# A change to a kernel

A Trainium2 kernel in raw Bass for eight cores. Each change is traced through the code before it is run; then its result is given, and at the end why.

## The inputs

From the reference program:

~~~python
kernel_name = 'mk_prb_d1_jaxref_2048_74f4a0'
def setup_inputs(seed: int = 0):
    np.random.seed(seed)
    _w = jnp.asarray
    def _L0_attn_setup():
        import jax, jax.numpy as jnp
        import numpy as np
        EPS = 1.1920929e-07
        def _rms(x):
            return x * jax.lax.rsqrt(jnp.mean(x * x, axis=-1, keepdims=True) + EPS)
        key = jax.random.key(seed)
        k0, k1, k2, k3 = jax.random.split(key, 4)
        B, S, D, DFF = (4, 2048, 2048, 8192)
        x = jax.random.normal(k0, (B, S, D), dtype=jnp.float32)
        w_qkv = jax.random.normal(k1, (3 * D, D), dtype=jnp.float32) * 0.02
        w_swiglu = jax.random.normal(k2, (2 * DFF, D), dtype=jnp.float32) * 0.02
        w_out = jax.random.normal(k3, (D, DFF), dtype=jnp.float32) * 0.02
        return {'x': x, 'w_qkv': w_qkv, 'w_swiglu': w_swiglu, 'w_out': w_out}
    _L0_attn_in = _L0_attn_setup()
    def _L0_ffn_setup():
        import jax, jax.numpy as jnp
        import numpy as np
        HIDDEN = 2048
        INTER = 8192
        SCALE = 64.0
        def fwht(x):
            orig_shape = x.shape
            n = orig_shape[-1]
            x = x.reshape(-1, n)
            h = 1
            while h < n:
                x = x.reshape(-1, n // (2 * h), 2, h)
                a, b = (x[:, :, 0, :], x[:, :, 1, :])
                x = jnp.stack([a + b, a - b], axis=2).reshape(-1, n)
                h *= 2
            return (x / jnp.sqrt(jnp.asarray(n, x.dtype))).reshape(orig_shape)
        key = jax.random.key(seed)
        ks = jax.random.split(key, 8)
        inp = jax.random.normal(ks[0], (4, 2048, HIDDEN), dtype=jnp.float32)
        SU_ug = jnp.where(jax.random.bernoulli(ks[1], 0.5, (HIDDEN,)), 1.0, -1.0).astype(jnp.float32)
        SU_dp = jnp.where(jax.random.bernoulli(ks[2], 0.5, (INTER,)), 1.0, -1.0).astype(jnp.float32)
        Wscale_ug = jax.random.uniform(ks[3], (2 * INTER,), jnp.float32, 0.5, 1.5)
        Wscale_dp = jax.random.uniform(ks[4], (HIDDEN,), jnp.float32, 0.5, 1.5)
        W_up = jax.random.normal(ks[5], (INTER, HIDDEN), dtype=jnp.float32) * 0.02
        W_gate = jax.random.normal(ks[6], (INTER, HIDDEN), dtype=jnp.float32) * 0.02
        W_down = jax.random.normal(ks[7], (HIDDEN, INTER), dtype=jnp.float32) * 0.02
        return {'input': inp, 'SU_ug': SU_ug, 'SU_dp': SU_dp, 'Wscale_ug': Wscale_ug, 'Wscale_dp': Wscale_dp, 'W_up': W_up, 'W_gate': W_gate, 'W_down': W_down}
    _L0_ffn_in = _L0_ffn_setup()
    _d = {
        "L0_attn_x": _L0_attn_in["x"],
        "L0_attn_w_qkv": _L0_attn_in["w_qkv"],
        "L0_attn_w_swiglu": _L0_attn_in["w_swiglu"],
        "L0_attn_w_out": _L0_attn_in["w_out"],
        "L0_ffn_SU_ug": _L0_ffn_in["SU_ug"],
        "L0_ffn_SU_dp": _L0_ffn_in["SU_dp"],
        "L0_ffn_Wscale_ug": _L0_ffn_in["Wscale_ug"],
        "L0_ffn_Wscale_dp": _L0_ffn_in["Wscale_dp"],
        "L0_ffn_W_up": _L0_ffn_in["W_up"],
        "L0_ffn_W_gate": _L0_ffn_in["W_gate"],
        "L0_ffn_W_down": _L0_ffn_in["W_down"],
    }
    _x0 = _d["L0_attn_x"]
    _d["L0_attn_x"] = jax.random.normal(jax.random.fold_in(jax.random.key(seed), 1), (2, 8192, 2048), dtype=_x0.dtype)
    del _x0
    return _d
~~~

## The kernel

This version passes the check below. Parts that the changes do not touch are left out, as marked.

~~~python
import numpy as np
import ml_dtypes
import concourse.bass as bass
import concourse.mybir as mybir
from contextlib import ExitStack
from concourse.bass_utils import run_bass_kernel_spmd
F32 = mybir.dt.float32
BF16 = mybir.dt.bfloat16
AF = mybir.ActivationFunctionType
ALU = mybir.AluOpType
D = 2048
T = 2048
NT = 4
TTK = 512
KCH = 16
NB = 48
NO = 16
EPS_RMS = 1.1920929e-07
EPS_LN = 1e-5
C1 = float(1.0 / (64.0 * np.sqrt(2048.0)))
C2 = float(1.0 / (64.0 * np.sqrt(8192.0)))
KB = 1024
def _had(n):
    h = np.array([[1.0]], np.float32)
    while h.shape[0] < n:
        h = np.block([[h, h], [h, -h]])
    return h
class Prog:
    def __init__(self, nc, es):
        self.nc = nc
        self.es = es
        ap = lambda *a, **k: nc.dram_tensor(*a, **k).ap()
        inp, mid = "ExternalInput", "Internal"
# ... lines 34 to 46 left out
        self.wscdp2 = ap("wscdp2", [128, 16], F32, kind=inp)
        self.su_dp2 = ap("su_dp2", [128, 64], F32, kind=inp)
        self.h128in = ap("h128in", [128, 128], BF16, kind=inp)
        self.out_fm = ap("out_fm", [D, T], F32, kind="ExternalOutput")
        self.mrow_sp = ap("mrow_sp", [NB, 128], F32, kind=mid)
        self.rows_sp = ap("rows_sp", [5, T], F32, kind=mid)
        self.xq_sp = ap("xq_sp", [NT, 128, KCH, TTK], BF16, kind=mid)
        self.r_sp = ap("r_sp", [NT, 128, KCH * TTK], BF16, kind=mid)
        self.y_sp = ap("y_sp", [NT, 128, KCH * TTK], BF16, kind=mid)
# ... lines 56 to 58 left out
        self.wdm_sp = ap("wdm_sp", [16, 128, 64 * 128], F32, kind=mid)
        self.wdh_sp = ap("wdh_sp", [16, 128, 64 * 128], BF16, kind=mid)
        sb = lambda *a: es.enter_context(nc.sbuf_tensor(*a))
# ... lines 62 to 73 left out
        self.bank = [es.enter_context(nc.psum_tensor(f"bank{i}", [128, TTK], F32)) for i in range(8)]
    def place(self, name, off, shape, dt):
        return self.nc.alloc_sbuf_tensor_at(name, shape, dt, offset=self.base + int(off))
    def at(self, name, kb, shape, dt):
        return self.place(name, (128 + kb) * KB, shape, dt)
    def sem(self, name):
        return self.es.enter_context(self.nc.semaphore(name))
    def sems(self, name, n):
        return [self.sem(f"{name}{i}") for i in range(n)]
    def w0(self, kc, c0, n):
        return self.big[:, kc * 2048 + c0:kc * 2048 + c0 + n]
    def w1(self, kc, c0, n):
        return self.big[:, 32768 + kc * 2048 + c0:32768 + kc * 2048 + c0 + n]
class Foreign:
    def __init__(self, g):
        self.g = g
        s = g.sem
        self.c_in = g.sems("f_c_in", 8)
        self.c_dv = s("f_c_dv")
        self.w_in = g.sems("f_w_in", 8)
        self.fm_in, self.tm_in = g.sems("f_fm_in", 5), g.sems("f_tm_in", 2)
        self.st_dv, self.sm_ac = s("f_st_dv"), s("f_sm_ac")
        self.mr_st, self.mb_in = s("f_mr_st"), s("f_mb_in")
        self.cen_dv = s("f_cen_dv")
        self.k_pe, self.sq_ac, self.sg_ac, self.e_ac = s("f_k_pe"), s("f_sq_ac"), s("f_sg_ac"), s("f_e_ac")
        self.v_pe, self.v_dv, self.a_dv, self.aw_dv = s("f_v_pe"), s("f_v_dv"), s("f_a_dv"), s("f_aw_dv")
        self.otm_in, self.ofm_in = s("o_tm_in"), s("o_fm_in")
        self.os_dv, self.os_ac, self.ov_dv = s("o_os_dv"), s("o_os_ac"), s("o_ov_dv")
        self.orow_st, self.obc_in = s("o_row_st"), s("o_bc_in")
        self.oxq_dv, self.oxq_st = s("o_xq_dv"), s("o_xq_st")
        self.rx_in, self.rx_dv, self.rx_st = g.sems("o_rx_in", 2), s("o_rx_dv"), g.sems("o_rx_st", 2)
        at = g.at
        self.xt = [at(f"f_xt{i}", 4 * i, [128, D], BF16) for i in range(2)]
        self.bco = at("f_bco", 8, [128, 512], F32)
        self.ot = [at(f"f_ot{i}", 10 + 2 * i, [128, TTK], F32) for i in range(2)]
        self.mbc = [at(f"f_mbc{i}", 14 + 0.5 * i, [128, 128], F32) for i in range(3)]
        self.acc_w = at("f_acc_w", 16, [128, D], F32)
        self.acc_kv = at("f_acc_kv", 24, [128, D], F32)
        self.xc = [at(f"f_xc{i}", 32 + 4 * i, [128, D], BF16) for i in range(5)]
# ... lines 113 to 118 left out
        self.os = at("f_os", 73.5, [128, 16], F32)
# ... lines 120 to 123 left out
        self.sudp = at("f_sudp", 74.75, [128, 64], F32)
        self.ps_k = g.bank[0:4]
        self.ps_v = g.bank[4:6]
    def sm(self, b, k, n=1):
        c = 16 * (b % 4) + k
        return self.smt[:, c:c + n]
    @staticmethod
    def own_first(b):
        return (b - 3) // 2 if b >= 3 and b % 2 == 1 and (b - 3) // 2 < NO else None
    @staticmethod
    def own_second(b):
        return (b - 4) // 2 if b >= 4 and b % 2 == 0 and (b - 4) // 2 < NO else None
# ... lines 136 to 176 left out
                q.dma_start(out=self.xo[:, :], in_=g.xo_fm[o]).then_inc(self.ofm_in, 16)
    def sync(self, s):
        g = self.g
        def mean_row(b):
            s.wait_ge(self.st_dv, 4 * b + 2)
            s.dma_start(out=g.mrow_sp[b:b + 1, :].rearrange("r t -> t r"),
                        in_=self.sm(b, 0)).then_inc(self.mr_st, 16)
            s.wait_ge(self.mr_st, 16 * (b + 1))
            if b >= 3:
                s.wait_ge(self.cen_dv, b - 2)
            s.dma_start(out=self.mbc[b % 3][:, :],
                        in_=g.mrow_sp[b].partition_broadcast(128)).then_inc(self.mb_in, 16)
        def rx_load(o, i):
            n = 4 * o + i
            if n >= 2:
                s.wait_ge(self.rx_st[n % 2], 16 * (n // 2))
            s.dma_start(out=self.rx[n % 2][:, :], in_=g.xo_fm[o][:, 512 * i:512 * i + 512]
                        ).then_inc(self.rx_in[n % 2], 16)
        mean_row(0)
        mean_row(1)
        s.dma_start(out=g.h128sb[:, :], in_=g.h128in[:, :]).then_inc(self.c_in[0], 16)
        s.dma_start(out=g.cmsk[:, :], in_=g.cmask[:, :]).then_inc(self.c_in[1], 16)
        s.dma_start(out=self.sudp[:, :], in_=g.su_dp2[:, :]).then_inc(self.c_in[2], 16)
        s.dma_start(out=g.suug[:, :], in_=g.su_ug2[:, :]).then_inc(self.c_in[3], 16)
        s.dma_start(out=self.tu[:, :], in_=g.wscu2[:, :]).then_inc(self.c_in[4], 16)
        s.dma_start(out=self.tg[:, :], in_=g.wscg2[:, :]).then_inc(self.c_in[5], 16)
        s.dma_start(out=self.td[:, :], in_=g.wscdp2[:, :]).then_inc(self.c_in[6], 16)
        for b in range(NB):
            if b + 2 < NB:
                mean_row(b + 2)
            o = self.own_first(b)
            if o is not None:
                rx_load(o, 0)
                rx_load(o, 1)
                s.wait_ge(self.ov_dv, 4 * (o + 1))
                s.dma_start(out=g.rows_sp[:, 128 * o:128 * o + 128].rearrange("r t -> t r"),
                            in_=self.os[:, 6:11], allow_slow_non_contiguous=True).then_inc(self.orow_st, 16)
                s.wait_ge(self.orow_st, 16 * (o + 1))
                s.dma_start(out=self.bco[:, :].rearrange("p (r t) -> p r t", r=4),
                            in_=g.rows_sp[0:4, 128 * o:128 * o + 128].partition_broadcast(128)
                            ).then_inc(self.obc_in, 16)
            o = self.own_second(b)
            if o is not None:
                s.wait_ge(self.oxq_dv, 8 * (o + 1))
                s.dma_start(out=g.xq_sp[o // 4][:, :, 128 * (o % 4):128 * (o % 4) + 128],
                            in_=self.xo[:, :].rearrange("p (k t) -> p k t", k=KCH)
                            ).then_inc(self.oxq_st, 16)
                for i in range(4):
                    n = 4 * o + i
                    s.wait_ge(self.rx_dv, 2 * (n + 1))
                    s.dma_start(out=g.res_sp[4 * i:4 * i + 4, :, 128 * o:128 * o + 128].rearrange(
                        "c p t -> p c t"),
                        in_=self.rx[n % 2][:, :].rearrange("p (c t) -> p c t", c=4)
                        ).then_inc(self.rx_st[n % 2], 16)
                    if i < 2:
                        rx_load(o, i + 2)
    def tensor(self, pe):
        g = self.g
        def keys(b):
            pe.wait_ge(self.cen_dv, b + 1)
            for c in range(4):
                if b == 0:
                    pe.wait_ge(self.w_in[c], 16)
                else:
                    pe.wait_ge(self.e_ac, 4 * (b - 1) + c + 1)
                for kc in range(KCH):
                    m = pe.matmul(self.ps_k[c][:, :], self.xc[b % 5][:, 128 * kc:128 * kc + 128],
                                  g.w0(kc, 512 * c, 512), start=(kc == 0), stop=(kc == KCH - 1))
                m.then_inc(self.k_pe, 1)
        def values(b):
            for c in range(4):
                n = 4 * b + c
                if b == 0:
                    pe.wait_ge(self.w_in[4 + c], 16)
                if n >= 2:
                    pe.wait_ge(self.v_dv, n - 1)
                for kc in range(KCH):
                    m = pe.matmul(self.ps_v[n % 2][:, :], self.xc[b % 5][:, 128 * kc:128 * kc + 128],
                                  g.w1(kc, 512 * c, 512), start=(kc == 0), stop=(kc == KCH - 1))
                m.then_inc(self.v_pe, 1)
        for b in range(NB):
            keys(b)
            if b >= 1:
                values(b - 1)
        values(NB - 1)
    def scalar(self, s):
        g = self.g
        def scale(b):
            s.wait_ge(self.st_dv, 4 * b + 3)
            s.activation(self.sm(b, 4), self.sm(b, 2), AF.Ln).then_inc(self.sm_ac, 1)
            s.wait_ge(self.sm_ac, 2 * b + 1)
            s.activation(self.sm(b, 5), self.sm(b, 4), AF.Exp, scale=-0.5).then_inc(self.sm_ac, 1)
        def own_scale(o):
            a = 5 * o
            s.wait_ge(self.os_dv, 4 * (o + 1))
            if o >= 1:
                s.wait_ge(self.orow_st, 16 * o)
            s.activation(self.os[:, 4:5], self.os[:, 2:3], AF.Ln).then_inc(self.os_ac, 1)
            s.activation(self.os[:, 5:6], self.os[:, 3:4], AF.Ln).then_inc(self.os_ac, 1)
            s.wait_ge(self.os_ac, a + 2)
            s.activation(self.os[:, 6:7], self.os[:, 4:5], AF.Exp, scale=-0.5).then_inc(self.os_ac, 1)
            s.activation(self.os[:, 11:12], self.os[:, 5:6], AF.Exp, scale=-0.5).then_inc(self.os_ac, 1)
            s.activation(self.os[:, 12:13], self.os[:, 4:5], AF.Exp, scale=0.5).then_inc(self.os_ac, 1)
        def square(b, c):
            s.wait_ge(self.k_pe, 4 * b + c + 1)
            if b or c:
                s.wait_ge(self.sq_ac, 4 * b + c)
            s.activation(self.junk[:, :], self.ps_k[c][:, :], AF.Square,
                         accum_out=self.sm(b, 6 + c)).then_inc(self.sq_ac, 1)
        scale(0)
        scale(1)
        for b in range(NB):
            square(b, 0)
            square(b, 1)
            if b + 2 < NB:
                scale(b + 2)
            square(b, 2)
            o = self.own_first(b)
            if o is not None:
                own_scale(o)
            square(b, 3)
            s.wait_ge(self.sq_ac, 4 * (b + 1))
            s.activation(self.junk[:, 0:4], self.sm(b, 6, 4), AF.Copy,
                         accum_out=self.sm(b, 10)).then_inc(self.sg_ac, 1)
            s.wait_ge(self.sg_ac, 3 * b + 1)
            s.activation(self.sm(b, 11), self.sm(b, 10), AF.Ln, scale=1.0 / D,
                         bias=self.sm(b, 3)).then_inc(self.sg_ac, 1)
            s.wait_ge(self.sg_ac, 3 * b + 2)
            s.activation(self.sm(b, 12), self.sm(b, 11), AF.Exp, scale=-0.5).then_inc(self.sg_ac, 1)
            s.wait_ge(self.sg_ac, 3 * b + 3)
            if b == 0:
                s.wait_ge(self.c_in[1], 16)
            if b >= 3:
                s.wait_ge(self.v_dv, 4 * (b - 2))
                s.wait_ge(self.aw_dv, b - 2)
            for c in range(4):
                s.activation(self.w[b % 3][:, 512 * c:512 * c + 512], self.ps_k[c][:, :], AF.Exp,
                             scale=self.sm(b, 12), bias=g.cmsk[:, b // 16:b // 16 + 1]
                             ).then_inc(self.e_ac, 1)
    def vector(self, v):
        g = self.g
        def stats(b):
            v.wait_ge(self.tm_in[b % 2], 16 * (b // 2 + 1))
            for c in range(4):
                m = v.bn_stats(self.bn[:, 6 * c:6 * c + 6], self.xt[b % 2][:, 512 * c:512 * c + 512])
            m.then_inc(self.st_dv, 1)
            v.wait_ge(self.st_dv, 4 * b + 1)
            if b >= 4:
                v.wait_ge(self.mr_st, 16 * (b - 3))
            v.bn_aggr(self.sm(b, 0, 2), self.bn[:, 0:24]).then_inc(self.st_dv, 1)
            v.wait_ge(self.st_dv, 4 * b + 2)
            v.tensor_scalar(self.sm(b, 2), self.sm(b, 1), 1.0 + EPS_RMS, EPS_RMS * EPS_LN,
                            ALU.mult, ALU.add).then_inc(self.st_dv, 1)
            v.wait_ge(self.st_dv, 4 * b + 3)
            v.tensor_single_scalar(self.sm(b, 3), self.sm(b, 2), EPS_RMS, ALU.mult
                                   ).then_inc(self.st_dv, 1)
        def centre(b):
            v.wait_ge(self.mb_in, 16 * (b + 1))
            v.wait_ge(self.fm_in[b % 5], 16 * (b // 5 + 1))
            x = self.xc[b % 5][:, :].rearrange("p (k t) -> p k t", k=KCH)
            v.tensor_sub(x, x, self.mbc[b % 3][:, :].unsqueeze(1).to_broadcast([128, KCH, 128])
                         ).then_inc(self.cen_dv, 1)
        def own_stats(o):
            v.wait_ge(self.otm_in, 16 * (o + 1))
            for c in range(4):
                m = v.bn_stats(self.bn[:, 24 + 6 * c:30 + 6 * c], self.xo[:, 512 * c:512 * c + 512])
            m.then_inc(self.os_dv, 1)
            v.wait_ge(self.os_dv, 4 * o + 1)
            v.bn_aggr(self.os[:, 0:2], self.bn[:, 24:48]).then_inc(self.os_dv, 1)
            v.wait_ge(self.os_dv, 4 * o + 2)
            v.tensor_scalar(self.os[:, 2:3], self.os[:, 1:2], 1.0 + EPS_RMS, EPS_RMS * EPS_LN,
                            ALU.mult, ALU.add).then_inc(self.os_dv, 1)
            v.tensor_single_scalar(self.os[:, 3:4], self.os[:, 1:2], EPS_LN, ALU.add
                                   ).then_inc(self.os_dv, 1)
        def own_rows(o):
            v.wait_ge(self.os_ac, 5 * (o + 1))
            v.tensor_mul(self.os[:, 7:8], self.os[:, 0:1], self.os[:, 6:7]).then_inc(self.ov_dv, 1)
            v.tensor_single_scalar(self.os[:, 8:9], self.os[:, 11:12], 1.0, ALU.add
                                   ).then_inc(self.ov_dv, 1)
            v.tensor_mul(self.os[:, 9:10], self.os[:, 0:1], self.os[:, 11:12]).then_inc(self.ov_dv, 1)
            v.scalar_tensor_tensor(self.os[:, 10:11], self.os[:, 11:12], C1, self.os[:, 12:13],
                                   ALU.mult, ALU.mult).then_inc(self.ov_dv, 1)
        def bcast(r):
            return self.bco[:, 128 * r:128 * r + 128].unsqueeze(1).to_broadcast([128, 4, 128])
        def own_xq(o):
            v.wait_ge(self.ofm_in, 16 * (o + 1))
            v.wait_ge(self.obc_in, 16 * (o + 1))
            for i in range(4):
                n = 4 * o + i
                x = self.xo[:, 512 * i:512 * i + 512].rearrange("p (k t) -> p k t", k=4)
                t = self.ot[i % 2][:, :].rearrange("p (k t) -> p k t", k=4)
                v.tensor_mul(t, x, bcast(0)).then_inc(self.oxq_dv, 1)
                v.wait_ge(self.oxq_dv, 2 * n + 1)
                v.tensor_sub(x, t, bcast(1)).then_inc(self.oxq_dv, 1)
        def own_res(o, i):
            n = 4 * o + i
            v.wait_ge(self.rx_in[n % 2], 16 * (n // 2 + 1))
            x = self.rx[n % 2][:, :].rearrange("p (k t) -> p k t", k=4)
            v.tensor_mul(x, x, bcast(2)).then_inc(self.rx_dv, 1)
            v.wait_ge(self.rx_dv, 2 * n + 1)
            v.tensor_sub(x, x, bcast(3)).then_inc(self.rx_dv, 1)
        def consts():
            v.memset(g.onesm[:, :], 1.0)
# ... lines 380 to 410 left out
            else:
                v.tensor_add(self.acc_w[:, :], self.acc_w[:, :], self.w[b % 3][:, :]
                             ).then_inc(self.aw_dv, 1)
        stats(0)
        stats(1)
        centre(0)
        for b in range(NB + 1):
# ... lines 418 to 437 left out
def gk(t, j):
    return 32 * t + j
def gv(t, j):
    return 32 * t + 16 + j
def gq(t, j):
    return 128 + 16 * t + j
def early(j):
    return (j + 1) * 5 // 8
# ... lines 446 to 458 left out
        at = g.at
        self.slot = [at(f"w_slot{i}", 16 * i, [128, KCH * TTK], BF16) for i in range(2)]
        self.kb = at("w_kb", 32, [128, KCH * TTK], BF16)
# ... lines 462 to 474 left out
        self.ps_s = g.bank[6]
        self.ps_c = g.bank[7]
    @staticmethod
    def sl(t, i):
        return t[:, i * TTK:(i + 1) * TTK]
    def xq(self, t):
        return self.slot[0] if t == 0 else self.xa[(t - 1) % 2]
    def yt(self, t):
        return self.slot[1 - t]
# ... lines 484 to 489 left out
    def sync(self, s):
        g, f = self.g, self.f
        def tile(t, dst, sem):
            s.dma_start(out=dst[:, :], in_=g.xq_sp[t].rearrange("p k t -> p (k t)")).then_inc(sem, 16)
        def r_store(t, j):
            n = 16 * t + j
            s.wait_ge(self.r_dv, n + 1)
            s.dma_start(out=self.sl(g.r_sp[t], j), in_=self.rb[j % 2][:, :]).then_inc(self.r_st[j % 2], 16)
        s.wait_ge(f.oxq_st, 16 * NO)
        s.wait_ge(f.rx_st[0], 16 * 2 * NO)
        s.wait_ge(f.rx_st[1], 16 * 2 * NO)
        s.wait_ge(f.st_dv, 4 * NB)
        s.wait_ge(f.cen_dv, NB)
        tile(0, self.slot[0], self.xq_in[0])
        s.wait_ge(self.cr_pe, 32)
        tile(1, self.slot[1], self.xq_in[1])
        for t in range(NT):
            for j in range(10):
                r_store(t, j)
            s.wait_ge(self.c_pe, gv(t, 15) + 1)
            if t < 2:
                tile(t + 2, self.slot[t], self.xq_in[t])
            elif t == 2:
                tile(0, self.slot[0], self.xq_in[0])
            else:
                tile(1, self.xa[0], self.xq_in[2])
                tile(2, self.xa[1], self.xq_in[3])
            for j in range(10, KCH):
                r_store(t, j)
        s.wait_ge(self.r_st[0], 16 * 32)
        s.wait_ge(self.r_st[1], 16 * 32)
        for t in range(NT):
            if t >= 1:
                s.wait_ge(self.y_dv, 16 * t)
            s.dma_start(out=self.rt[:, :], in_=g.r_sp[t]).then_inc(self.r_in, 16)
            if t == 1:
                s.wait_ge(self.c_pe, gq(1, 15) + 1)
                tile(3, self.xa[0], self.xq_in[2])
            if t == 2:
                for j in range(KCH):
                    self.y_store(s, 2, j)
# ... lines 531 to 610 left out
    def scalar(self, s):
        f = self.f
        def leave(n, group, dst):
            s.wait_ge(self.c_pe, group + 1)
            s.copy(dst, self.ps_a[n % 3][:, :]).then_inc(self.cp_ac, 1)
            if n >= 2:
                s.wait_ge(self.s_pe, n - 1)
            s.activation(self.sqb[n % 2][:, :], self.ps_a[n % 3][:, :], AF.Square).then_inc(self.sq_ac, 1)
        def ratio(t, j):
            n = 16 * t + j
            s.wait_ge(self.sc_dv, 2 * (n + 1))
            s.copy(self.g.carry[:, j:j + 1], self.wc[n % 2][:, TTK - 1:TTK]).then_inc(self.rc_ac, 1)
            s.copy(self.g.carry[:, 16 + j:17 + j], self.kvc[n % 2][:, TTK - 1:TTK]).then_inc(self.rc_ac, 1)
            s.wait_ge(self.rc_ac, 4 * n + 1)
            s.activation(self.wc[n % 2][:, :], self.wc[n % 2][:, :], AF.Ln,
                         bias=self.g.eps[:, 1:2]).then_inc(self.rc_ac, 1)
            s.wait_ge(self.rc_ac, 4 * n + 3)
            s.activation(self.wc[n % 2][:, :], self.wc[n % 2][:, :], AF.Exp, scale=-1.0
                         ).then_inc(self.rc_ac, 1)
        def weight(t, j):
            n = 16 * t + j
            s.wait_ge(self.ks_dv, n + 1)
            s.activation(self.sl(self.kb, j), self.tmp[n % 2][:, :], AF.Exp).then_inc(self.x_ac, 1)
        for t in range(NT):
            for j in range(KCH):
                n = 16 * t + j
                if t >= 1:
                    s.wait_ge(self.sc_dv, 2 * (16 * (t - 1) + j + 1))
                else:
                    s.wait_ge(f.v_pe, 4 * NB)
                leave(n, gk(t, j), self.sl(self.kb, j))
                if t >= 1 and j < 6:
                    ratio(t - 1, 10 + j)
            self.sigma(s, t)
            weight(t, 0)
            for j in range(KCH):
                if j + 1 < KCH:
                    weight(t, j + 1)
                for i in range(early(j - 1) if j else 0, early(j)):
                    ratio(t, i)
        for t in range(NT):
            for j in range(KCH):
                n = 64 + 16 * t + j
                if t == 0:
                    if j == 0:
                        s.wait_ge(self.c_pe, gv(3, 15) + 1)
                else:
                    if j == 0:
                        self.sigma(s, 4 + t - 1)
                    s.wait_ge(self.z_dv, 16 * (t - 1) + j + 1)
                leave(n, gq(t, j), self.sl(self.kq, j))
                if t == 0 and j < 6:
                    ratio(3, 10 + j)
                if t >= 1 and j < 8:
                    self.act_sigmoid(s, 16 * (t - 1) + 2 * j)
                    self.act_sigmoid(s, 16 * (t - 1) + 2 * j + 1)
# ... lines 667 to 689 left out
    def vector(self, v):
        g = self.g
        def scaled(t, j):
            n = 16 * t + j
            if j == 0:
                v.wait_ge(self.sg_ac, 2 * (t + 1))
                v.wait_ge(self.cp_ac, 16 * (t + 1))
            if n >= 2:
                v.wait_ge(self.x_ac, n - 1)
            v.tensor_mul(self.tmp[n % 2][:, :], self.sl(self.kb, j), self.sig[:, :]).then_inc(self.ks_dv, 1)
        def value(t, j):
            n = 16 * t + j
            v.wait_ge(self.x_ac, n + 1)
            v.wait_ge(self.c_pe, gv(t, j) + 1)
            if n >= 8:
                v.wait_ge(self.sc_dv, 2 * (n - 7))
            v.tensor_mul(self.sl(self.wvr, n % 8), self.ps_v[n % 3][:, :], self.sl(self.kb, j)
                         ).then_inc(self.wv_dv, 1)
        def running(t, j):
            n = 16 * t + j
            if t >= 1:
                v.wait_ge(self.rc_ac, 4 * (n - 16) + 2)
            if n >= 2:
                v.wait_ge(self.r_dv, n - 1)
            w, wv = self.sl(self.kb, j), self.sl(self.wvr, n % 8)
            v.tensor_tensor_scan(self.wc[n % 2][:, :], w, w, g.carry[:, j:j + 1], ALU.add, ALU.bypass
                                 ).then_inc(self.sc_dv, 1)
            v.wait_ge(self.wv_dv, n + 1)
            v.tensor_tensor_scan(self.kvc[n % 2][:, :], wv, wv, g.carry[:, 16 + j:17 + j], ALU.add,
                                 ALU.bypass).then_inc(self.sc_dv, 1)
        def ratio(t, j):
            n = 16 * t + j
            v.wait_ge(self.rc_ac, 4 * (n + 1))
            if n >= 2:
                v.wait_ge(self.r_st[j % 2], 16 * (n // 2))
            v.tensor_mul(self.rb[j % 2][:, :], self.kvc[n % 2][:, :], self.wc[n % 2][:, :]
                         ).then_inc(self.r_dv, 1)
        v.wait_ge(self.cr_pe, 32)
        v.tensor_copy(g.carry[:, :], self.ps_c[:, 0:32]).then_inc(self.cr_dv, 1)
        v.wait_ge(self.cr_dv, 1)
        for t in range(NT):
            scaled(t, 0)
            for j in range(KCH):
                if j + 1 < KCH:
                    scaled(t, j + 1)
                value(t, j)
                for i in range(early(j - 1) if j else 0, early(j)):
                    running(t, i)
                    if i >= 1:
                        ratio(t, i - 1)
            for i in range(10, KCH):
                running(t, i)
                ratio(t, i - 1)
            ratio(t, KCH - 1)
        for t in range(1, NT):
            for j in range(8):
                self.query(v, t - 1, 2 * j)
                self.query(v, t - 1, 2 * j + 1)
                self.result(v, t - 1, 2 * j)
                self.result(v, t - 1, 2 * j + 1)
NSLOT = 768
NPIECE = 128
RING = 5
NXH = 32
XO = 18
WO = XO + 3 * NXH + 3
def unit_done(n):
    m = n - WO
    if not 0 <= m < 3 * NPIECE or m % 3 == 0:
        return None
    return 2 * (m // 3) + m % 3 - 1
# ... lines 761 to 763 left out
def slot_of(n):
    r, m = divmod(n, 192)
    if m < 128:
        return 2 * r, r % 2, m
    return 2 * r + 1, r % 2, m - 128
class Ffn:
    def __init__(self, g, own):
# ... lines 771 to 775 left out
        self.sg_ac, self.mid_dv = s("ff_sg_ac"), s("ff_mid_dv")
        self.b_in, self.ob_dv, self.ob_st = g.sems("ff_b_in", 2), s("ff_ob_dv"), g.sems("ff_ob_st", 2)
        self.xh_in, self.xh_dv, self.xh_pe, self.xh_st = s("xh_in"), s("xh_dv"), s("xh_pe"), s("xh_st")
        self.wm_st, self.wd_in, self.wd_dv = s("ff_wm_st"), g.sems("ff_wd_in", 3), s("ff_wd_dv")
        self.wd_pe, self.wd_ac, self.wd_st = s("ff_wd_pe"), s("ff_wd_ac"), s("ff_wd_st")
        at = g.at
        self.ring = [at(f"ff_ring{i}", kb, [128, 2048], BF16) for i, kb in enumerate((52, 56, 60, 64, 48))]
        self.sg = [at(f"ff_sg{i}", 32 + 2 * i, [128, TTK], F32) for i in range(2)]
        self.ob = [at(f"ff_ob{i}", 36 + 2 * i, [128, TTK], F32) for i in range(2)]
        self.wx = [at(f"ff_wx{i}", kb, [128, 1024], F32) for i, kb in enumerate((40, 44, 68))]
        self.wb = [at(f"ff_wb{i}", 72 + 2 * i, [128, 1024], BF16) for i in range(2)]
        self.we = at("ff_we", 76, [128, 1024], BF16)
        self.s0 = at("ff_s0", 76, [128, 128], F32)
# ... lines 789 to 791 left out
        self.ps_h = [g.bank[3], g.bank[6]]
    def mid(self, k, t):
        return self.g.big[:, k * 1024 + t * TTK:k * 1024 + (t + 1) * TTK]
    def actt(self, k, t):
        return self.own.slot[1 - t][:, k * TTK:(k + 1) * TTK]
# ... lines 797 to 800 left out
    def nout(st, oc, t):
        return 32 * (st // 2) + 2 * oc + t
# ... lines 803 to 820 left out
    def sync(self, s):
# ... lines 822 to 825 left out
        def base_load(m):
            st, oc, t = 2 * (m // 32) + 1, (m % 32) // 2, m % 2
            tt = 2 * (m // 32 % 2) + t
            if m >= 2:
                s.wait_ge(self.ob_st[t], 16 * (m // 2))
            src = g.res_sp if st < 4 else g.proj_sp
            s.dma_start(out=self.ob[t][:, :], in_=src[oc][:, tt * TTK:(tt + 1) * TTK]).then_inc(self.b_in[t], 16)
        def store(m):
            st, oc, t = 2 * (m // 32) + 1, (m % 32) // 2, m % 2
# ... lines 835 to 839 left out
        def unit_load(u):
            src = g.wdT[u] if u < NPIECE else g.wdm_sp[(u - NPIECE) // 8][
                :, 1024 * (u % 8):1024 * (u % 8) + 1024]
            s.dma_start(out=self.wx[2 * u % 3][:, :], in_=src).then_inc(self.wd_in[2 * u % 3], 16)
        def xh_load(x):
            tt, pc = divmod(x, 8)
            if x >= 1:
                s.wait_ge(self.xh_pe, 2 * x)
            s.dma_start(out=self.wb[0][:, :].rearrange("p (k t) -> p k t", k=KCH),
                        in_=g.xq_sp[tt][:, :, 64 * pc:64 * pc + 64]).then_inc(self.xh_in, 16)
            if x >= 2:
                s.wait_ge(self.xh_dv, 11 * (x - 2) + 3)
            s.dma_start(out=self.s0[:, 64 * (x % 2):64 * (x % 2) + 64],
                        in_=g.rows_sp[4, 64 * x:64 * x + 64].partition_broadcast(128)
                        ).then_inc(self.xh_in, 16)
        for n in range(NSLOT):
            st, h, i = slot_of(n)
# ... lines 857 to 889 left out
                    for t in range(2):
                        base_load(self.nout(st, oc + 1, t))
            u = unit_done(n)
            if u is not None and u < NPIECE:
                s.wait_ge(self.wd_dv, 6 * (u + 1))
                s.dma_start(out=g.wdm_sp[u // 8].rearrange("p (a k o) -> p a k o", a=8, k=8)[
                    :, :, u % 8, :],
                    in_=self.wx[(2 * u + 1) % 3][:, :].rearrange("p (a o) -> p a o", a=8)
                    ).then_inc(self.wm_st, 16)
                s.wait_ge(self.wm_st, 16 * (u + 1))
                unit_load(u + 2)
            elif u is not None:
                s.wait_ge(self.wd_dv, 6 * u + 4)
                if u + 2 < 2 * NPIECE:
                    unit_load(u + 2)
            u = unit_done(n - 2) if n >= 2 else None
            if u is not None and u >= NPIECE:
                k = u - NPIECE
                s.wait_ge(self.wd_ac, 2 * (k + 1))
# ... lines 909 to 964 left out
    def scalar(self, s):
        g, own = self.g, self.own
        for n in range(NSLOT):
            st, h, i = slot_of(n)
            if n == 0:
                own.sigma(s, 7)
            if st % 2 == 0 and i % 2 == 1:
                p = i // 2
                for t in range(2):
                    m = self.nmid(st, p, t)
                    s.wait_ge(self.f_pe, 2 * n + t + 1)
                    if m >= 2:
                        s.wait_ge(self.mid_dv, m - 1)
                    if st < 4:
                        s.activation(self.sg[t][:, :], self.ps_g[t][:, :], AF.Silu).then_inc(self.sg_ac, 1)
                    else:
                        s.activation(self.sg[t][:, :], self.ps_g[t][:, :], AF.Silu,
                                     scale=g.combg[:, p:p + 1]).then_inc(self.sg_ac, 1)
            if 1 <= n < 17:
                own.act_sigmoid(s, 48 + n - 1)
            u = unit_done(n - 1) if n >= 1 else None
            if u is not None and u >= NPIECE:
                k = u - NPIECE
                if k >= 1:
                    s.wait_ge(self.wd_st, 16 * k)
                for c in range(2):
                    s.wait_ge(self.wd_pe, 2 * k + c + 1)
                    s.activation(self.we[:, c * TTK:(c + 1) * TTK], self.ps_h[c][:, :], AF.Copy,
                                 scale=C2).then_inc(self.wd_ac, 1)
    def vector(self, v):
        g, own = self.g, self.own
        def transform(o):
            u, r = divmod(o, 6)
            s, d = divmod(r, 2)
            first, other = self.wx[2 * u % 3], self.wx[(2 * u + 1) % 3]
            src = other if s == 1 else first
            dst = first if s == 1 else other
            if s == 2 and u >= NPIECE:
                dst = self.wb[u % 2]
                if u >= NPIECE + 2:
                    v.wait_ge(self.wd_pe, 2 * (u - NPIECE - 1))
            width = 128 * 2 ** s
            i3 = src[:, :].rearrange("p (b two w) -> p b two w", two=2, w=width)
            o3 = dst[:, :].rearrange("p (b two w) -> p b two w", two=2, w=width)
            if o == 0:
                v.wait_ge(self.xh_dv, 11 * NXH)
            if r == 0:
                v.wait_ge(self.wd_in[2 * u % 3], 16 * (u // 3 + 1))
            if o >= 1:
                v.wait_ge(self.wd_dv, o - d)
            if d == 0:
                v.tensor_add(o3[:, :, 0, :], i3[:, :, 0, :], i3[:, :, 1, :]).then_inc(self.wd_dv, 1)
            else:
                v.tensor_sub(o3[:, :, 1, :], i3[:, :, 0, :], i3[:, :, 1, :]).then_inc(self.wd_dv, 1)
        def xh_scale(x):
            v.wait_ge(self.xh_in, 32 * (x + 1))
# ... lines 1021 to 1096 left out
        def sync(s):
            f.sync(s)
            own.sync(s)
            ffn.sync(s)
# ... lines 1101 to 1104 left out
        def vector(v):
            f.vector(v)
            own.vector(v)
            ffn.vector(v)
        def scalar(s):
            f.scalar(s)
            own.scalar(s)
            ffn.scalar(s)
# ... lines 1113 to 1123 left out
def _tile_w(wT):
    K, O = wT.shape
# ... lines 1126 to 1128 left out
def _prep_inputs(L0_attn_x, L0_attn_w_qkv, L0_attn_w_swiglu, L0_attn_w_out,
# ... lines 1130 to 1150 left out
    shared = dict(
        wqkvT=wqkvT, wswT=wswT, wugT=wugT, woutT=woutT, wdT=wdT,
        su_ug2=c2v(L0_ffn_SU_ug, 16), su_dp2=c2v(L0_ffn_SU_dp, 64),
        wscu2=c2v(np.asarray(L0_ffn_Wscale_ug, np.float32)[:8192], 64),
        wscg2=c2v(np.asarray(L0_ffn_Wscale_ug, np.float32)[8192:], 64),
        wscdp2=c2v(L0_ffn_Wscale_dp, 16),
        h128in=_had(128).astype(ml_dtypes.bfloat16))
    in_maps = []
    for c in range(8):
        b, l = divmod(c, 4)
# ... lines 1161 to 1167 left out
        m.update(xf_fm=xf_fm, xf_tm=xf_tm, xo_fm=f(xfm[b, NO * l:NO * l + NO]),
                 xo_tm=f(xtm[b, NO * l:NO * l + NO]), cmask=cm)
# ... lines 1170 to 1181 left out
~~~

## The check

Each version is built for the chip and then run in the instruction-level simulator with its race detector on. The run must end, and the outputs must be finite and agree with the reference within bounds. A version can fail by a data race, a semaphore race, a deadlock, NaN or inf, wrong values, a read of memory that it has not written, or a refusal by the build. The simulator fills memory that was never written with NaN and refuses most reads of bytes that still belong to an earlier tile.

## Change 1, to the kernel above

~~~diff
--- before.py
+++ after.py
@@ -47,9 +47,9 @@
         self.wscdp2 = ap("wscdp2", [128, 16], F32, kind=inp)
         self.su_dp2 = ap("su_dp2", [128, 64], F32, kind=inp)
         self.h128in = ap("h128in", [128, 128], BF16, kind=inp)
+        self.eye = ap("eye", [128, 128], F32, kind=inp)
         self.out_fm = ap("out_fm", [D, T], F32, kind="ExternalOutput")
-        self.mrow_sp = ap("mrow_sp", [NB, 128], F32, kind=mid)
-        self.rows_sp = ap("rows_sp", [5, T], F32, kind=mid)
+        self.s0_sp = ap("s0_sp", [NO, 128, 128], F32, kind=mid)
         self.xq_sp = ap("xq_sp", [NT, 128, KCH, TTK], BF16, kind=mid)
         self.r_sp = ap("r_sp", [NT, 128, KCH * TTK], BF16, kind=mid)
         self.y_sp = ap("y_sp", [NT, 128, KCH * TTK], BF16, kind=mid)
@@ -89,24 +89,29 @@
         self.g = g
         s = g.sem
         self.c_in = g.sems("f_c_in", 8)
+        self.on_dv = s("f_on_dv")
         self.c_dv = s("f_c_dv")
         self.w_in = g.sems("f_w_in", 8)
         self.fm_in, self.tm_in = g.sems("f_fm_in", 5), g.sems("f_tm_in", 2)
         self.st_dv, self.sm_ac = s("f_st_dv"), s("f_sm_ac")
-        self.mr_st, self.mb_in = s("f_mr_st"), s("f_mb_in")
+        self.dg_dv, self.mb_pe = s("f_dg_dv"), s("f_mb_pe")
         self.cen_dv = s("f_cen_dv")
         self.k_pe, self.sq_ac, self.sg_ac, self.e_ac = s("f_k_pe"), s("f_sq_ac"), s("f_sg_ac"), s("f_e_ac")
         self.v_pe, self.v_dv, self.a_dv, self.aw_dv = s("f_v_pe"), s("f_v_dv"), s("f_a_dv"), s("f_aw_dv")
         self.otm_in, self.ofm_in = s("o_tm_in"), s("o_fm_in")
         self.os_dv, self.os_ac, self.ov_dv = s("o_os_dv"), s("o_os_ac"), s("o_ov_dv")
-        self.orow_st, self.obc_in = s("o_row_st"), s("o_bc_in")
+        self.odg_dv, self.ob_pe, self.ob_ac, self.os_st = s("o_dg_dv"), s("o_b_pe"), s("o_b_ac"), s("o_s_st")
         self.oxq_dv, self.oxq_st = s("o_xq_dv"), s("o_xq_st")
         self.rx_in, self.rx_dv, self.rx_st = g.sems("o_rx_in", 2), s("o_rx_dv"), g.sems("o_rx_st", 2)
         at = g.at
         self.xt = [at(f"f_xt{i}", 4 * i, [128, D], BF16) for i in range(2)]
         self.bco = at("f_bco", 8, [128, 512], F32)
         self.ot = [at(f"f_ot{i}", 10 + 2 * i, [128, TTK], F32) for i in range(2)]
-        self.mbc = [at(f"f_mbc{i}", 14 + 0.5 * i, [128, 128], F32) for i in range(3)]
+        self.odg = at("f_odg", 10, [128, 640], F32)
+        self.eye = at("f_eye", 14, [128, 128], F32)
+        self.dg = at("f_dg", 14.5, [128, 128], F32)
+        self.ones = at("f_ones", 15, [128, 128], F32)
+        self.s0 = at("f_s0", 15.5, [128, 128], F32)
         self.acc_w = at("f_acc_w", 16, [128, D], F32)
         self.acc_kv = at("f_acc_kv", 24, [128, D], F32)
         self.xc = [at(f"f_xc{i}", 32 + 4 * i, [128, D], BF16) for i in range(5)]
@@ -124,6 +129,8 @@
         self.sudp = at("f_sudp", 74.75, [128, 64], F32)
         self.ps_k = g.bank[0:4]
         self.ps_v = g.bank[4:6]
+        self.ps_m = g.bank[6][:, 0:128]
+        self.ps_b = g.bank[7]
     def sm(self, b, k, n=1):
         c = 16 * (b % 4) + k
         return self.smt[:, c:c + n]
@@ -177,23 +184,13 @@
                 q.dma_start(out=self.xo[:, :], in_=g.xo_fm[o]).then_inc(self.ofm_in, 16)
     def sync(self, s):
         g = self.g
-        def mean_row(b):
-            s.wait_ge(self.st_dv, 4 * b + 2)
-            s.dma_start(out=g.mrow_sp[b:b + 1, :].rearrange("r t -> t r"),
-                        in_=self.sm(b, 0)).then_inc(self.mr_st, 16)
-            s.wait_ge(self.mr_st, 16 * (b + 1))
-            if b >= 3:
-                s.wait_ge(self.cen_dv, b - 2)
-            s.dma_start(out=self.mbc[b % 3][:, :],
-                        in_=g.mrow_sp[b].partition_broadcast(128)).then_inc(self.mb_in, 16)
         def rx_load(o, i):
             n = 4 * o + i
             if n >= 2:
                 s.wait_ge(self.rx_st[n % 2], 16 * (n // 2))
             s.dma_start(out=self.rx[n % 2][:, :], in_=g.xo_fm[o][:, 512 * i:512 * i + 512]
                         ).then_inc(self.rx_in[n % 2], 16)
-        mean_row(0)
-        mean_row(1)
+        s.dma_start(out=self.eye[:, :], in_=g.eye[:, :]).then_inc(self.c_in[7], 16)
         s.dma_start(out=g.h128sb[:, :], in_=g.h128in[:, :]).then_inc(self.c_in[0], 16)
         s.dma_start(out=g.cmsk[:, :], in_=g.cmask[:, :]).then_inc(self.c_in[1], 16)
         s.dma_start(out=self.sudp[:, :], in_=g.su_dp2[:, :]).then_inc(self.c_in[2], 16)
@@ -202,19 +199,12 @@
         s.dma_start(out=self.tg[:, :], in_=g.wscg2[:, :]).then_inc(self.c_in[5], 16)
         s.dma_start(out=self.td[:, :], in_=g.wscdp2[:, :]).then_inc(self.c_in[6], 16)
         for b in range(NB):
-            if b + 2 < NB:
-                mean_row(b + 2)
             o = self.own_first(b)
             if o is not None:
                 rx_load(o, 0)
                 rx_load(o, 1)
-                s.wait_ge(self.ov_dv, 4 * (o + 1))
-                s.dma_start(out=g.rows_sp[:, 128 * o:128 * o + 128].rearrange("r t -> t r"),
-                            in_=self.os[:, 6:11], allow_slow_non_contiguous=True).then_inc(self.orow_st, 16)
-                s.wait_ge(self.orow_st, 16 * (o + 1))
-                s.dma_start(out=self.bco[:, :].rearrange("p (r t) -> p r t", r=4),
-                            in_=g.rows_sp[0:4, 128 * o:128 * o + 128].partition_broadcast(128)
-                            ).then_inc(self.obc_in, 16)
+                s.wait_ge(self.ob_ac, 2 * (o + 1))
+                s.dma_start(out=g.s0_sp[o], in_=self.s0[:, :]).then_inc(self.os_st, 16)
             o = self.own_second(b)
             if o is not None:
                 s.wait_ge(self.oxq_dv, 8 * (o + 1))
@@ -243,9 +233,24 @@
                     m = pe.matmul(self.ps_k[c][:, :], self.xc[b % 5][:, 128 * kc:128 * kc + 128],
                                   g.w0(kc, 512 * c, 512), start=(kc == 0), stop=(kc == KCH - 1))
                 m.then_inc(self.k_pe, 1)
-        def values(b):
+        def spread(b):
+            pe.wait_ge(self.dg_dv, b + 1)
+            if b >= 1:
+                pe.wait_ge(self.cen_dv, b)
+            pe.matmul(self.ps_m, self.ones[:, :], self.dg[:, :], start=True, stop=True
+                      ).then_inc(self.mb_pe, 1)
+        def own_spread(o, i):
+            pe.wait_ge(self.odg_dv, 5 * (o + 1))
+            if o or i:
+                pe.wait_ge(self.ob_ac, 2 * o + i)
+            w = 128 if i else 512
+            pe.matmul(self.ps_b[:, 0:w], self.ones[:, :], self.odg[:, 512 * i:512 * i + w],
+                      start=True, stop=True).then_inc(self.ob_pe, 1)
+        def values(b, o):
             for c in range(4):
                 n = 4 * b + c
+                if o is not None and c >= 2:
+                    own_spread(o, c - 2)
                 if b == 0:
                     pe.wait_ge(self.w_in[4 + c], 16)
                 if n >= 2:
@@ -254,11 +259,16 @@
                     m = pe.matmul(self.ps_v[n % 2][:, :], self.xc[b % 5][:, 128 * kc:128 * kc + 128],
                                   g.w1(kc, 512 * c, 512), start=(kc == 0), stop=(kc == KCH - 1))
                 m.then_inc(self.v_pe, 1)
+        pe.wait_ge(self.on_dv, 1)
+        spread(0)
+        spread(1)
         for b in range(NB):
             keys(b)
+            if b + 2 < NB:
+                spread(b + 2)
             if b >= 1:
-                values(b - 1)
-        values(NB - 1)
+                values(b - 1, self.own_first(b))
+        values(NB - 1, None)
     def scalar(self, s):
         g = self.g
         def scale(b):
@@ -269,8 +279,6 @@
         def own_scale(o):
             a = 5 * o
             s.wait_ge(self.os_dv, 4 * (o + 1))
-            if o >= 1:
-                s.wait_ge(self.orow_st, 16 * o)
             s.activation(self.os[:, 4:5], self.os[:, 2:3], AF.Ln).then_inc(self.os_ac, 1)
             s.activation(self.os[:, 5:6], self.os[:, 3:4], AF.Ln).then_inc(self.os_ac, 1)
             s.wait_ge(self.os_ac, a + 2)
@@ -313,6 +321,15 @@
                 s.activation(self.w[b % 3][:, 512 * c:512 * c + 512], self.ps_k[c][:, :], AF.Exp,
                              scale=self.sm(b, 12), bias=g.cmsk[:, b // 16:b // 16 + 1]
                              ).then_inc(self.e_ac, 1)
+            if o is not None:
+                s.wait_ge(self.ob_pe, 2 * o + 1)
+                if o >= 1:
+                    s.wait_ge(self.rx_dv, 8 * o)
+                s.copy(self.bco[:, :], self.ps_b[:, :]).then_inc(self.ob_ac, 1)
+                s.wait_ge(self.ob_pe, 2 * o + 2)
+                if o >= 1:
+                    s.wait_ge(self.os_st, 16 * o)
+                s.copy(self.s0[:, :], self.ps_b[:, 0:128]).then_inc(self.ob_ac, 1)
     def vector(self, v):
         g = self.g
         def stats(b):
@@ -321,8 +338,6 @@
                 m = v.bn_stats(self.bn[:, 6 * c:6 * c + 6], self.xt[b % 2][:, 512 * c:512 * c + 512])
             m.then_inc(self.st_dv, 1)
             v.wait_ge(self.st_dv, 4 * b + 1)
-            if b >= 4:
-                v.wait_ge(self.mr_st, 16 * (b - 3))
             v.bn_aggr(self.sm(b, 0, 2), self.bn[:, 0:24]).then_inc(self.st_dv, 1)
             v.wait_ge(self.st_dv, 4 * b + 2)
             v.tensor_scalar(self.sm(b, 2), self.sm(b, 1), 1.0 + EPS_RMS, EPS_RMS * EPS_LN,
@@ -330,11 +345,14 @@
             v.wait_ge(self.st_dv, 4 * b + 3)
             v.tensor_single_scalar(self.sm(b, 3), self.sm(b, 2), EPS_RMS, ALU.mult
                                    ).then_inc(self.st_dv, 1)
+            if b >= 1:
+                v.wait_ge(self.mb_pe, b)
+            v.tensor_scalar_mul(self.dg[:, :], self.eye[:, :], self.sm(b, 0)).then_inc(self.dg_dv, 1)
         def centre(b):
-            v.wait_ge(self.mb_in, 16 * (b + 1))
+            v.wait_ge(self.mb_pe, b + 1)
             v.wait_ge(self.fm_in[b % 5], 16 * (b // 5 + 1))
             x = self.xc[b % 5][:, :].rearrange("p (k t) -> p k t", k=KCH)
-            v.tensor_sub(x, x, self.mbc[b % 3][:, :].unsqueeze(1).to_broadcast([128, KCH, 128])
+            v.tensor_sub(x, x, self.ps_m.unsqueeze(1).to_broadcast([128, KCH, 128])
                          ).then_inc(self.cen_dv, 1)
         def own_stats(o):
             v.wait_ge(self.otm_in, 16 * (o + 1))
@@ -356,11 +374,15 @@
             v.tensor_mul(self.os[:, 9:10], self.os[:, 0:1], self.os[:, 11:12]).then_inc(self.ov_dv, 1)
             v.scalar_tensor_tensor(self.os[:, 10:11], self.os[:, 11:12], C1, self.os[:, 12:13],
                                    ALU.mult, ALU.mult).then_inc(self.ov_dv, 1)
+            v.wait_ge(self.ov_dv, 4 * (o + 1))
+            for r in range(5):
+                v.tensor_scalar_mul(self.odg[:, 128 * r:128 * r + 128], self.eye[:, :],
+                                    self.os[:, 6 + r:7 + r]).then_inc(self.odg_dv, 1)
         def bcast(r):
             return self.bco[:, 128 * r:128 * r + 128].unsqueeze(1).to_broadcast([128, 4, 128])
         def own_xq(o):
             v.wait_ge(self.ofm_in, 16 * (o + 1))
-            v.wait_ge(self.obc_in, 16 * (o + 1))
+            v.wait_ge(self.ob_ac, 2 * (o + 1))
             for i in range(4):
                 n = 4 * o + i
                 x = self.xo[:, 512 * i:512 * i + 512].rearrange("p (k t) -> p k t", k=4)
@@ -411,6 +433,8 @@
             else:
                 v.tensor_add(self.acc_w[:, :], self.acc_w[:, :], self.w[b % 3][:, :]
                              ).then_inc(self.aw_dv, 1)
+        v.memset(self.ones[:, :], 1.0).then_inc(self.on_dv, 1)
+        v.wait_ge(self.c_in[7], 16)
         stats(0)
         stats(1)
         centre(0)
@@ -776,13 +800,13 @@
         self.sg_ac, self.mid_dv = s("ff_sg_ac"), s("ff_mid_dv")
         self.b_in, self.ob_dv, self.ob_st = g.sems("ff_b_in", 2), s("ff_ob_dv"), g.sems("ff_ob_st", 2)
         self.xh_in, self.xh_dv, self.xh_pe, self.xh_st = s("xh_in"), s("xh_dv"), s("xh_pe"), s("xh_st")
-        self.wm_st, self.wd_in, self.wd_dv = s("ff_wm_st"), g.sems("ff_wd_in", 3), s("ff_wd_dv")
+        self.wm_st, self.wd_in, self.wd_dv = g.sems("ff_wm_st", 2), g.sems("ff_wd_in", 2), s("ff_wd_dv")
         self.wd_pe, self.wd_ac, self.wd_st = s("ff_wd_pe"), s("ff_wd_ac"), s("ff_wd_st")
         at = g.at
         self.ring = [at(f"ff_ring{i}", kb, [128, 2048], BF16) for i, kb in enumerate((52, 56, 60, 64, 48))]
         self.sg = [at(f"ff_sg{i}", 32 + 2 * i, [128, TTK], F32) for i in range(2)]
         self.ob = [at(f"ff_ob{i}", 36 + 2 * i, [128, TTK], F32) for i in range(2)]
-        self.wx = [at(f"ff_wx{i}", kb, [128, 1024], F32) for i, kb in enumerate((40, 44, 68))]
+        self.wx = [at(f"ff_wx{i}", kb, [128, 1024], F32) for i, kb in enumerate((40, 44, 68, 72))]
         self.wb = [at(f"ff_wb{i}", 72 + 2 * i, [128, 1024], BF16) for i in range(2)]
         self.we = at("ff_we", 76, [128, 1024], BF16)
         self.s0 = at("ff_s0", 76, [128, 128], F32)
@@ -840,7 +864,7 @@
         def unit_load(u):
             src = g.wdT[u] if u < NPIECE else g.wdm_sp[(u - NPIECE) // 8][
                 :, 1024 * (u % 8):1024 * (u % 8) + 1024]
-            s.dma_start(out=self.wx[2 * u % 3][:, :], in_=src).then_inc(self.wd_in[2 * u % 3], 16)
+            s.dma_start(out=self.wx[2 * (u % 2)][:, :], in_=src).then_inc(self.wd_in[u % 2], 16)
         def xh_load(x):
             tt, pc = divmod(x, 8)
             if x >= 1:
@@ -850,7 +874,7 @@
             if x >= 2:
                 s.wait_ge(self.xh_dv, 11 * (x - 2) + 3)
             s.dma_start(out=self.s0[:, 64 * (x % 2):64 * (x % 2) + 64],
-                        in_=g.rows_sp[4, 64 * x:64 * x + 64].partition_broadcast(128)
+                        in_=g.s0_sp[x // 2][:, 64 * (x % 2):64 * (x % 2) + 64]
                         ).then_inc(self.xh_in, 16)
         for n in range(NSLOT):
             st, h, i = slot_of(n)
@@ -890,18 +914,18 @@
                     for t in range(2):
                         base_load(self.nout(st, oc + 1, t))
             u = unit_done(n)
-            if u is not None and u < NPIECE:
+            if u is not None:
                 s.wait_ge(self.wd_dv, 6 * (u + 1))
-                s.dma_start(out=g.wdm_sp[u // 8].rearrange("p (a k o) -> p a k o", a=8, k=8)[
-                    :, :, u % 8, :],
-                    in_=self.wx[(2 * u + 1) % 3][:, :].rearrange("p (a o) -> p a o", a=8)
-                    ).then_inc(self.wm_st, 16)
-                s.wait_ge(self.wm_st, 16 * (u + 1))
-                unit_load(u + 2)
-            elif u is not None:
-                s.wait_ge(self.wd_dv, 6 * u + 4)
+                if u >= NPIECE - 2 and u <= NPIECE:
+                    for i in range(2):
+                        s.wait_ge(self.wm_st[i], 16 * (63 if u < NPIECE else 64))
                 if u + 2 < 2 * NPIECE:
                     unit_load(u + 2)
+                if u < NPIECE:
+                    s.dma_start(out=g.wdm_sp[u // 8].rearrange("p (a k o) -> p a k o", a=8, k=8)[
+                        :, :, u % 8, :],
+                        in_=self.wx[2 * (u % 2) + 1][:, :].rearrange("p (a o) -> p a o", a=8)
+                        ).then_inc(self.wm_st[u % 2], 16)
             u = unit_done(n - 2) if n >= 2 else None
             if u is not None and u >= NPIECE:
                 k = u - NPIECE
@@ -996,20 +1020,25 @@
         def transform(o):
             u, r = divmod(o, 6)
             s, d = divmod(r, 2)
-            first, other = self.wx[2 * u % 3], self.wx[(2 * u + 1) % 3]
+            first = self.wx[2 * (u % 2)]
+            other = self.wx[2 * (u % 2) + 1] if u < NPIECE else self.wx[1]
             src = other if s == 1 else first
             dst = first if s == 1 else other
             if s == 2 and u >= NPIECE:
                 dst = self.wb[u % 2]
-                if u >= NPIECE + 2:
+                if u < NPIECE + 2:
+                    v.wait_ge(self.wm_st[1], 16 * 64)
+                else:
                     v.wait_ge(self.wd_pe, 2 * (u - NPIECE - 1))
+            if r == 0 and 2 <= u <= NPIECE + 1:
+                v.wait_ge(self.wm_st[u % 2 if u < NPIECE else 0], 16 * (min(u, NPIECE) // 2))
             width = 128 * 2 ** s
             i3 = src[:, :].rearrange("p (b two w) -> p b two w", two=2, w=width)
             o3 = dst[:, :].rearrange("p (b two w) -> p b two w", two=2, w=width)
             if o == 0:
                 v.wait_ge(self.xh_dv, 11 * NXH)
             if r == 0:
-                v.wait_ge(self.wd_in[2 * u % 3], 16 * (u // 3 + 1))
+                v.wait_ge(self.wd_in[u % 2], 16 * (u // 2 + 1))
             if o >= 1:
                 v.wait_ge(self.wd_dv, o - d)
             if d == 0:
@@ -1154,7 +1183,7 @@
         wscu2=c2v(np.asarray(L0_ffn_Wscale_ug, np.float32)[:8192], 64),
         wscg2=c2v(np.asarray(L0_ffn_Wscale_ug, np.float32)[8192:], 64),
         wscdp2=c2v(L0_ffn_Wscale_dp, 16),
-        h128in=_had(128).astype(ml_dtypes.bfloat16))
+        h128in=_had(128).astype(ml_dtypes.bfloat16), eye=np.eye(128, dtype=np.float32))
     in_maps = []
     for c in range(8):
         b, l = divmod(c, 4)
~~~

### Trace

1. Hunks, in order.
   - DRAM: adds input `eye` and `s0_sp` [16,128,128]; drops `mrow_sp` and `rows_sp`.
   - Foreign init: drops `mr_st`, `mb_in`, `orow_st`, `obc_in`; adds `on_dv`, `dg_dv`, `mb_pe`, `odg_dv`, `ob_pe`, `ob_ac`, `os_st`. Adds `odg` at 10 KiB, `eye` 14, `dg` 14.5, `ones` 15, `s0` 15.5. `ps_m` is in bank 6, `ps_b` is bank 7.
   - Foreign.sync: the row round trips go; `eye` is loaded on `c_in[7]`; `s0` is stored to `s0_sp[o]` on `os_st`.
   - tensor: `spread`, `own_spread`, and `values(b, o)`.
   - scalar: loses the `orow_st` wait; copies bank 7 to `bco` and `s0`.
   - vector: writes `dg`, `odg` and `ones`; `centre` reads PSUM; the `mr_st` wait goes.
   - Ffn: a fourth `wx` at 72 KiB; two-way `wd_in` and `wm_st`; `xh_load` reads `s0_sp`; store and load are reordered.
   - `_prep_inputs` supplies `eye`.

2. Mean broadcast. ones^T times diag(mean) gives every partition the row of means, fp32 128x128, one bank. `ones` is ordered by `on_dv`, `eye` by `c_in[7]`, and `sm(b, 0)` by the `st_dv` wait. Whether left-out lines also use `c_in[7]` cannot be seen.
   - b=0: `dg_dv`=1, spread(0) gives `mb_pe`=1.
   - stats(1) waits `mb_pe` 1 before rewriting `dg`. spread(1) waits `dg_dv` 2 and `cen_dv` 1; centre(0) needs only `mb_pe` 1, so this start makes no cycle.
   - b=20: spread(20) waits `dg_dv` 21 and `cen_dv` 20, so centre(19) has finished reading bank 6. Last: spread(47) follows keys(45).

   Bank 6 is ordered both ways. `centre` has one PSUM input and an SBUF output, which is legal for VectorE.

3. Does `odg` collide with `ot`? It covers 10 to 12.5 KiB: `ot[0]` and part of `ot[1]`. `own_xq` waits `ob_ac` 2(o+1); the second copy follows `ob_pe` 2o+2, so both matmuls have read `odg`. The next `odg` write is later vector work, with intervening semaphore waits. Closed by `v.wait_ge(self.ob_ac, 2 * (o + 1))`.

4. Bank 7 and `bco`.
   - o=0: `own_spread(0,0)` waits `odg_dv` 5; scalar copies, `ob_ac`=1; `own_spread(0,1)` waits 1.
   - o=8: waits `odg_dv` 45, `ob_ac` 16, then 17.
   - o=15: waits 80, 30, 31. The last scalar read of bank 7 precedes scalar's exponentials at b=34, whose `e_ac` PE waits for in keys(35).

   `bco` reuse waits `rx_dv` 8o, the end of own_res(o-1). 512 fp32 columns fill exactly one bank.

5. Could PE wait in `values(2, 0)` at c=2 on `odg_dv` 5 while vector waits for that c=2? Scalar's `own_scale(0)` needs `k_pe` of keys(3), which PE issued earlier. The place of `own_rows` in the vector loop is left out, so no cycle is shown.

6. Removed waits. `mr_st` guarded the DMA read of `sm(b,0)`; the replacement reader is vector itself, followed by counted waits. `orow_st` guarded a DMA read of `os`; now vector reads it for `odg`, and `own_scale(o+1)` waits `os_dv` of the later own_stats. These close. But `orow_st` also ordered the DRAM row store before later DRAM reads, on the same sync stream, and that duty needs a successor.

7. Who waits for `os_st`? The only printed wait is scalar's `s.wait_ge(self.os_st, 16 * o)` for o=1..15.
   - o=1 waits 16, covering store 0. o=8 waits 128, covering stores 0 to 7. o=15 waits 240, covering stores 0 to 14.
   - Store 15, at sync b=33, raises the count to 256, which nobody waits for. `os_st` is a name new in this diff, so an unaltered left-out line cannot hold the wait.

8. Does something later order store 15 anyway? Its source `s0` is at 15.5 to 16 KiB. Own's `slot[0]` is at 0 KiB with 16 x 512 bf16 = 16 KiB, so it covers 0 to 16 KiB. `tile(0, self.slot[0], self.xq_in[0])` overwrites `s0` after waits on `oxq_st`, `rx_st`, `st_dv` and `cen_dv`. `oxq_st` and `rx_st` count other DMAs; the last two count vector work. None is raised by completion of store 15. The DMA-engines page of the Trainium skill states that completion is not FIFO per issuing engine and that the completion semaphore is the ordering an author has. The DMA read of `s0` and the DMA write of `slot[0]` therefore have no order.

9. The DRAM side: `xh_load(30)` and `xh_load(31)` read `g.s0_sp[15]`. Their waits are `xh_pe` and `xh_dv`, neither tied to store 15. For `s0_sp[0..14]` the path is `os_st` 240, scalar copy, `ob_ac` 32, sync; for 15 there is none. This is a second unordered pair. By elapsed time the store should long be done, so values would likely be right; the order is still unstated.

10. Ffn ring.
   - u=0 loads `wx[0]`, u=1 `wx[2]`; u=2 loads `wx[0]` after `wd_dv` 6. At u=2 vector waits `wm_st[0]` 16, store 0, before writing `wx[1]`; middle u=64 waits 512.
   - u=126: 63 stores per parity precede `unit_load(128)`, and the waits are 16*63. u=128 waits 16*64.
   - u=128 and 129 use `wx[1]` and wait `wm_st[0]` 1024, store 126. `wb`, over `wx[3]`, waits `wm_st[1]` 1024, store 127.
   - Last: u=255 waits `wd_in[1]` 16*128 and `wd_pe` 252.

   Each parity has one load or store in flight before its wait, so the counts are unambiguous. `wx[3]` is first written at u=1, after `xh_dv` 11*32; whether `wb[1]` still feeds a store then is in left-out lines.

11. Values. Columns 512 to 639 of `odg` hold os column 10, the former row 4, so `s0_sp[x // 2]` with half `x % 2` gives the same 64 tokens on every partition.

12. Weighing. The pipeline's counts and PSUM handoffs close on the printed lines. The missing completion wait for the sixteenth `s0` store holds on every schedule: first against `tile(0, slot[0])` in SBUF, then against `xh_load(30)` in DRAM. A detector that demands a semaphore should report a data race; the remaining chance of a pass lies in it crediting same-queue order.

Verdict before the run: it fails with a data race (chance of passing: 27 in 100).

### Result

The version passed the check.

## Why change 1 passed

A near version failed with a data race:

~~~text
PsumBankConflict: PSUM bank conflict (core 0): PE WRITE(bank6) and the earlier DVE READ(bank6) both use PSUM bank 6, partitions 0-31, and nothing orders them: the earlier instruction is DVE instruction #18 and engine PE is only synchronized with DVE instructions through #17.
Prior Instruction I-39926 : DVE TensorTensor out=[dt.bfloat16@f_xc0_56_set:[[2048, 128], [1, 2048]]] in=[dt.bfloat16@f_xc0_56_set:[[2048, 128], [1, 2048]], dt.float32@bank6_set:[[512, 128], [0, 16], [1, 128]]] op=AluOpType.subtract  update:S[f_cen_dv]++1
[cut]
~~~

From that version to this one:

~~~diff
--- before.py
+++ after.py
@@ -130,6 +130,5 @@
         self.ps_k = g.bank[0:4]
         self.ps_v = g.bank[4:6]
-        self.ps_m = [g.bank[6][:, 128 * i:128 * i + 128] for i in range(2)]
-        self.ps_s = g.bank[6][:, 256:384]
+        self.ps_m = g.bank[6][:, 0:128]
         self.ps_b = g.bank[7]
     def sm(self, b, k, n=1):
@@ -237,21 +236,20 @@
         def spread(b):
             pe.wait_ge(self.dg_dv, b + 1)
-            if b >= 2:
-                pe.wait_ge(self.cen_dv, b - 1)
-            pe.matmul(self.ps_m[b % 2], self.ones[:, :], self.dg[:, :], start=True, stop=True
+            if b >= 1:
+                pe.wait_ge(self.cen_dv, b)
+            pe.matmul(self.ps_m, self.ones[:, :], self.dg[:, :], start=True, stop=True
                       ).then_inc(self.mb_pe, 1)
-        def own_spread(o):
+        def own_spread(o, i):
             pe.wait_ge(self.odg_dv, 5 * (o + 1))
-            if o >= 1:
-                pe.wait_ge(self.ob_ac, 2 * o)
-            pe.matmul(self.ps_b[:, :], self.ones[:, :], self.odg[:, 0:512], start=True, stop=True
-                      ).then_inc(self.ob_pe, 1)
-            pe.matmul(self.ps_s, self.ones[:, :], self.odg[:, 512:640], start=True, stop=True
-                      ).then_inc(self.ob_pe, 1)
+            if o or i:
+                pe.wait_ge(self.ob_ac, 2 * o + i)
+            w = 128 if i else 512
+            pe.matmul(self.ps_b[:, 0:w], self.ones[:, :], self.odg[:, 512 * i:512 * i + w],
+                      start=True, stop=True).then_inc(self.ob_pe, 1)
         def values(b, o):
             for c in range(4):
                 n = 4 * b + c
-                if o is not None and c == 2:
-                    own_spread(o)
+                if o is not None and c >= 2:
+                    own_spread(o, c - 2)
                 if b == 0:
                     pe.wait_ge(self.w_in[4 + c], 16)
@@ -332,5 +330,5 @@
                 if o >= 1:
                     s.wait_ge(self.os_st, 16 * o)
-                s.copy(self.s0[:, :], self.ps_s).then_inc(self.ob_ac, 1)
+                s.copy(self.s0[:, :], self.ps_b[:, 0:128]).then_inc(self.ob_ac, 1)
     def vector(self, v):
         g = self.g
@@ -355,5 +353,5 @@
             v.wait_ge(self.fm_in[b % 5], 16 * (b // 5 + 1))
             x = self.xc[b % 5][:, :].rearrange("p (k t) -> p k t", k=KCH)
-            v.tensor_sub(x, x, self.ps_m[b % 2].unsqueeze(1).to_broadcast([128, KCH, 128])
+            v.tensor_sub(x, x, self.ps_m.unsqueeze(1).to_broadcast([128, KCH, 128])
                          ).then_inc(self.cen_dv, 1)
         def own_stats(o):
~~~

PSUM bank 6 is where it could most easily break. The next block's mean is written while VectorE may still be reading the previous one, and two engines conflict per bank and 32-partition quadrant, whatever the columns. The message (bank 6, partitions 0-31) and the Trainium skill's PSUM page agree on that rule.

The near version split bank 6 into `self.ps_m[b % 2]` and waited `cen_dv` only from `b >= 2`, at `b - 1`. DVE #18 subtracts in `f_xc0` with bank 6 as input. Counting one `ones` memset and eight instructions in each of `stats(0)` and `stats(1)` makes it `centre(0)`. #17 is the second `dg` write, which `spread(1)` gets through `dg_dv` 2. The printed part does not name the PE write, but it is `spread(1)`: `spread(0)` has waited only `dg_dv` 1, and every later PE write to bank 6 follows `keys(0)`, which waits `cen_dv` 1.

This version adds `if b >= 1:` / `pe.wait_ge(self.cen_dv, b)`, so `spread(1)` waits for `centre(0)`, and in general `spread(b)` for `centre(b-1)`. In the other direction `centre` waits `mb_pe` `b + 1`. The near version also kept `ps_s` in bank 6; this one puts it in bank 7, where `pe.wait_ge(self.ob_ac, 2 * o + i)` holds the second matmul until ScalarE has copied the first result.

On a chip. No chip run of this version is shown, and a pass in the simulator leaves that open.

The trace in hindsight. The forecast was wrong. In step 8, "None is raised by completion of store 15" is true, but the conclusion that the two DMAs "therefore have no order" is false; step 9 repeated it with "for 15 there is none", and step 12 built the verdict on it. That no wait names `os_st` 256 is true, but step 8 took one clause of the DMA page and left out the fact that the page gives just before it. Each engine's semaphore increment is strongly ordered: it lands after every earlier write of that SDMA engine.

The `s0` store (sync, b=33) and the last `xq_sp` store (sync, b=34) both have a slowest dimension that 16 divides on both sides, so by the page k = 16 for each. `s.wait_ge(f.oxq_st, 16 * NO)` therefore also covers store 15 before `tile(0, self.slot[0], ...)` and before `xh_load(30)`. How the detector credits this is not shown; it reported nothing.

Step 2 closed the real bank 6 risk. Step 5 asked only about `odg_dv`; the new PE wait on `ob_ac` also needed a cycle check. Scalar's copies at b follow exponentials whose printed `v_dv` wait reaches only block b-3, which PE has already done. The `aw_dv` and `rx_dv` waits there end in vector work whose order is left out, so the printed lines alone do not close that check.

To carry over. When a broadcast moves into PSUM, check each write against every earlier reader of the whole bank, not of its columns. When a DMA's own semaphore loses its last wait, check whether a later DMA on the same queue that uses all the same SDMA engines is waited to its full count.
